# A change to a kernel

A Trainium2 kernel in raw Bass. Each change is traced through the code before it is run; then its result is given, and at the end why.

## The inputs

From the reference program:

~~~python
kernel_name = 'mk_early_fusion_d1_tok_img1024_r4_052d98'
~~~

The reference program's inputs, by name, type and shape:

~~~text
x: float32 [64, 3, 96, 96]
txt: float32 [64, 77, 256]
L0_tok_pixel_masks: float32 [4, 1, 168, 168]
L0_tok_conv_w: float32 [256, 3, 14, 14]
L0_tok_class_emb: float32 [256]
L0_tok_la_ln_q_g: float32 [256]
L0_tok_la_ln_q_b: float32 [256]
L0_tok_la_wq: float32 [256, 256]
L0_tok_la_ln_kv_g: float32 [256]
L0_tok_la_ln_kv_b: float32 [256]
L0_tok_la_wkv: float32 [256, 512]
L0_tok_la_proj_w: float32 [256, 256]
L0_tok_la_proj_b: float32 [256]
L0_tok_ga_ln_q_g: float32 [256]
L0_tok_ga_ln_q_b: float32 [256]
L0_tok_ga_wq: float32 [256, 256]
L0_tok_ga_ln_kv_g: float32 [256]
L0_tok_ga_ln_kv_b: float32 [256]
L0_tok_ga_wkv: float32 [256, 512]
L0_tok_ga_proj_w: float32 [256, 256]
L0_tok_ga_proj_b: float32 [256]
L0_tok_mod_w: float32 [256, 256]
L0_tok_mod_b: float32 [256]
L0_attn_ln_g: float32 [256]
L0_attn_ln_b: float32 [256]
L0_attn_w_qkv: float32 [256, 768]
L0_attn_b_qkv: float32 [768]
L0_attn_w_rel: float32 [16, 16]
L0_attn_w_out: float32 [256, 256]
L0_attn_b_out: float32 [256]
L0_ffn_expert_weights: float32 [2048, 2]
L0_ffn_expert_indices: int32 [2048, 2]
L0_ffn_w1_A: float32 [512, 256]
L0_ffn_w1_B: float32 [512, 1024]
L0_ffn_w2_A: float32 [512, 1024]
L0_ffn_w2_B: float32 [512, 256]
~~~

## The kernel

This version passes the check below. Parts that the changes do not touch are left out, as marked.

~~~python
from contextlib import ExitStack
import math
# ... lines 3 to 9 stand in the diff
NB, CIN, IMG = 64, 3, 96
C = 256
PS, CS, WIN = 14, 3, 2
NW = CS * CS
HW = WIN * WIN
TXT, T = 77, 82
H8, DH8 = 8, 32
NH, HD = 16, 16
HG, NT = 4, 4
GW = HG * T
NE, RANK, FF, TOPK = 8, 64, 1024, 2
NTOK = 2048
NTILE = 39
NSLOT = 48
EPS = 1e-5
PIX = CIN * PS * PS
# ... lines 26 to 32 stand in the diff
        self.nc, self.ctx, self.made = nc, ctx, {}
    def __getitem__(self, name):
        if name not in self.made:
            self.made[name] = self.ctx.enter_context(self.nc.semaphore(name))
        return self.made[name]
def row(ap, parts):
    return ap.rearrange("(a n) -> a n", a=1).to_broadcast([parts, ap.shape[0]])
def tokenizer_block(nc, ctx, S, I, R, A, L, big, pout, cout, ident_all, banks):
    NN = NTOK // 128 * TOPK
# ... lines 42 to 56 left out
    rs_order += [[("q", 1, 0)], [("lg", 1, 0)]]
    rs_count = {item: n + 1 for n, group in enumerate(rs_order) for item in group}
    v_count = {item: 1 + sum(it[0] == "kv" for it in items[:n]) for n, item in enumerate(items) if item[0] == "kv"}
# ... lines 60 to 67 stand in the diff
     sg, sgx, sgs, sgr, sel, gaggT, wgs, bs, pe) = (L[name] for name in LATE)
    kv_half = [A["qk"][:].rearrange("p k n -> p (k n)")[:, 0:NW * 2 * C].rearrange("p (n c) -> p n c", c=2 * C), L["kv"]]
    kv = kv_half[0]
    cwT = sb("cwT", [PCH, 5, C])
    red = sb("red", [128, 2, C])
    wq = sb("wq", [128, 2, C]); wkv = sb("wkv", [128, 2, 2 * C])
    gwq = sb("gwq", [128, 2, C])
    early = sb("early", [128, 4 * 4 * T])
    shiftb = early[:, 0:1024].rearrange("p (k c n) -> p k c n", k=4, c=2)
    bq_row = early[:, 1024:1024 + C]
    gbq_row = sb("gbq_row", [128, C])
    pj_row = sb("pj_row", [128, C]); gpj_row = sb("gpj_row", [HB, C])
# ... lines 80 to 86 stand in the diff
    hit, total, upto, rank, more = (kv[:, k, 0:NE * NN].rearrange("p (e n) -> p e n", e=NE) for k in range(5))
    ntile = sb("ntile", [128, NE]); tend = sb("tend", [128, NE]); base = sb("base", [128, NE]); one8 = sb("one8", [128, NE])
# ... lines 89 to 95 stand in the diff
    def shift(k):
        return cols[:, 4 * k + 2:4 * k + 4]
    def stat_of(item):
        kind, h, k = item
        return {"kv": 10 * h + 1 + k, "q": 10 * h, "lg": 20 + h, "gq": 22}[kind]
# ... lines 101 to 104 left out
    def sync(sp):
        sp.dma_start(cwT[:], I["conv_rows"]).then_inc(S["conv_in"], 16)
        for k, (lo, hi) in enumerate(GROUPS):
            if k == 2:
                sp.dma_start(ei[:], I["ff_expert_indices"]).then_inc(S["r_in"], 16)
                sp.dma_start(ew[:], I["ff_expert_weights"]).then_inc(S["r_in"], 16)
                sp.dma_start(steps[:], I["steps"]).then_inc(S["r_in"], 16)
                sp.dma_start(upper[:], I["upper"]).then_inc(S["r_in"], 16)
                sp.dma_start(keep[:], I["keep"]).then_inc(S["r_in"], 16)
            if k == 3:
# ... lines 115 to 122 stand in the diff
            sp.dma_start(patches[:, lo:hi, :, :], I["patches"][:, lo:hi, :, :]).then_inc(S["img_in%d" % k], 16)
        sp.dma_start(wqkv[:], I["at_w_qkv"].rearrange("(c p) n -> p c n", p=128)).then_inc(S["wqkv_in"], 16)
        sp.dma_start(gwq[:], I["ga_wq"].rearrange("(c p) n -> p c n", p=128)).then_inc(S["gaw_in"], 16)
        sp.dma_start(gwkv[:], I["ga_wkv"].rearrange("(c p) n -> p c n", p=128)).then_inc(S["gaw_in"], 16)
        for name, tile in (("la_proj_w", wpj), ("mod_w", wmod), ("ga_proj_w", gwpj)):
            sp.dma_start(tile[:], I[name].rearrange("(c p) n -> p c n", p=128)).then_inc(S["prw_in"], 16)
        sp.dma_start(pj_row[:], row(I["la_proj_b"], 128)).then_inc(S["prw_in"], 16)
        sp.dma_start(mod_row[:], row(I["mod_b"], 128)).then_inc(S["prw_in"], 16)
        sp.dma_start(gpj_row[:], row(I["ga_proj_b"], HB)).then_inc(S["prw_in"], 16)
        sp.dma_start(sel[:], I["sel"]).then_inc(S["prw_in"], 16)
        sp.dma_start(A["wout"][:], I["at_w_out"].rearrange("(c p) n -> p c n", p=128)).then_inc(S["a_w_in"], 16)
        sp.dma_start(A["out_row"][:], row(I["at_b_out"], 128)).then_inc(S["a_w_in"], 16)
        for name in ("qrel", "kt0", "kt1", "wrel", "own"):
            sp.dma_start(A[name][:], I[name]).then_inc(S["a_w_in"], 16)
        sp.dma_start(fused[:, HW + 1:T, :], I["txt"]).then_inc(S["txt_in"], 16)
        sp.wait_ge(S["zero_row"], 1)
        sp.dma_start(R["slot_rows"].rearrange("(j p) c -> p j c", p=128),
                     A["xh"][:, 0, :].bitcast(U16).unsqueeze(1).to_broadcast([128, NTILE, 2 * C])).then_inc(S["rows_set"], 16)
# ... lines 141 to 148 left out
        for k, (lo, hi) in enumerate(H_LOADS[:NFIRST]):
            sp.dma_start(H[:, lo:hi, :], R["fused"][128 * lo:128 * hi, :].rearrange("(n p) c -> p n c", p=128)).then_inc(S["h_in%d" % k], 16)
    def gpsimd(pool):
        pool.memset(mhalf[:], -0.5).then_inc(S["mhalf_set"], 1)
        pool.memset(A["vs"][:], 1.0)
        pool.memset(A["xh"][:, 0, :], 0.0).then_inc(S["zero_row"], 1)
# ... lines 155 to 165 left out
                pool.wait_ge(S["red_sum"], 8 * h + k - 1)
            pool.tensor_tensor(red[:, h, :], pe[:, 0, :] if k == 1 else red[:, h, :], pe[:, k, :], ALU.add).then_inc(S["red_sum"], 1)
        def residual(h):
# ... lines 169 to 178 stand in the diff
            pool.tensor_scalar(rst3, A["mv6"][:, n:n + 3, 1], 1.0 + EPS, EPS * EPS, ALU.mult, ALU.add).then_inc(S["a_var"], 3)
            pool.wait_ge(S["a_var"], n + 3)
            pool.tensor_tensor(rst3, rst3, mhalf[:], ALU.pow).then_inc(S["a_rst"], 3)
        def prepare(n):
            pool.wait_ge(S["a_rst"], 6)
            pool.wait_ge(S["xT_done"], n - 2)
            pool.tensor_scalar(A["xh"][:, n % 3, :], H[:, n, :], A["mv6"][:, n, 0:1], A["rst6"][:, n:n + 1], ALU.subtract, ALU.mult).then_inc(S["xh_ready"], 1)
        rstd(0)
        for k in range(1, NW):
            add_patch(0, k)
            if k % 3 == 2:
# ... lines 190 to 198 stand in the diff
            add_patch(1, k)
            if k == 2:
                rstd(5)
            if k == 5:
                rstd(6)
# ... lines 204 to 210 stand in the diff
        prepare(4)
        prepare(5)
    def tensor(te):
        def keep_busy(room, n):
            for _ in range(n):
                te.matmul(room[:, 0:128], ones[:], ones[:], start=True, stop=True)
# ... lines 217 to 246 left out
        def project(n):
            kind = items[n][0]
# ... lines 249 to 261 left out
            lo = C if kind == "lg" else 0
# ... lines 263 to 285 left out
        def quarter(k):
# ... lines 287 to 296 left out
            for c in range(2):
                mm = te.matmul(quarter_room(k), wqkv[:, c, 128 * k:128 * k + 128], A["hT"][:, c, 0:4 * T],
                               start=(c == 0), stop=(c == 1))
            mm.then_inc(S["qk_done"], 1)
        def out_row():
            te.wait_ge(S["bvb_ready"], 1)
            te.wait_ge(S["a_w_in"], 16 * 7)
            te.wait_ge(S["tail_act"], 4)
# ... lines 305 to 310 stand in the diff
            for c in range(2):
                mm = te.transpose(PS8[4][:, c * 128:c * 128 + 128], agg[:, c * 128:c * 128 + 128], ident_all[:])
# ... lines 313 to 344 left out
        for n in range(6):
            conv(n)
            if n == 1:
# ... lines 348 to 350 left out
                te.matmul(PS8[5][:, NE * NN:2 * NE * NN], ones[:], hit.rearrange("p e n -> p (e n)"), start=True, stop=True).then_inc(S["r_ps"], 1)
# ... lines 352 to 359 left out
        for n in range(10):
# ... lines 361 to 369 left out
            if n == 8:
# ... lines 371 to 373 left out
                        mm = te.matmul(PS8[5][:, j:j + 1], wqkv[:, c, 128 * j:128 * j + 128], cols[:, 18 + c:19 + c],
                                       start=(c == 0), stop=(c == 1))
# ... lines 376 to 381 stand in the diff
        local_out(0)
        project(10)
# ... lines 384 to 411 left out
    def scalar(act):
# ... lines 413 to 479 left out
        for n in range(11, 22):
# ... lines 481 to 483 left out
            if n == 12:
                act.wait_ge(S["bias_ps"], 1)
                for c in range(2):
                    ins = act.activation(wqkv[:, c, :], wqkv[:, c, :], ACT.Copy, scale=cols[:, 16 + c:17 + c])
                ins.then_inc(S["wqkv_scaled"], 1)
            if n == 13:
                global_exponent(0)
            if n == 14:
                act.wait_ge(S["bias_read"], 1)
                act.activation(A["bvb"][:], cols[:, 24:26].unsqueeze(2).to_broadcast([128, 2, 128]), ACT.Copy).then_inc(S["bvb_ready"], 1)
            if n == 16:
                copy_gaggT(0)
            if n == 17:
                act.wait_ge(S["a_w_in"], 16 * 7)
                act.wait_ge(S["a_step"], 2)
                for a in range(2):
                    for t in range(2):
                        act.activation(A["qadd"][:, a, t, :], A["qrel"][:, a, :], ACT.Identity, bias=A["bown"][:, a, t:t + 1])
                        ins = act.activation(A["kadd"][:, a, t, :], A["kt0"][:, a, :], ACT.Identity, bias=A["bown"][:, a, 2 + t:3 + t],
                                             scale=A["wrel"][:, a, t, 0:1])
                ins.then_inc(S["kadd_half"], 1)
        for n in range(3):
            copy_token(n)
    def vector(v):
        def rchain(ins):
            rchain.n += 1
            ins.then_inc(S["r_step"], 1)
            v.wait_ge(S["r_step"], rchain.n)
        rchain.n = 0
        v.memset(ones[:], 1.0).then_inc(S["ones_set"], 1)
# ... lines 514 to 517 left out
        rchain(v.tensor_tensor(ok[:], ec[:], ef[:], ALU.is_equal))
        v.tensor_tensor(R["weight"][:], ok[:], ew[:], ALU.mult)
        for e in range(NE):
            ins = v.tensor_scalar(hit[:, e, :], ec[:], float(e), None, ALU.is_equal)
        ins.then_inc(S["r_hit"], 1)
        v.wait_ge(S["r_ps"], 1)
        rchain(v.tensor_copy(total, PS8[5][:, NE * NN:2 * NE * NN].rearrange("p (e n) -> p e n", e=NE)))
# ... lines 525 to 535 stand in the diff
        rchain(v.tensor_tensor(base[:], tend[:], ntile[:], ALU.subtract))
        rchain(v.tensor_scalar(base[:], base[:], 128.0, None, ALU.mult))
        rchain(v.tensor_tensor(rank, upto, total, ALU.subtract))
        rchain(v.tensor_tensor(rank, rank, PS8[5][:, 0:NE * NN].rearrange("p (e n) -> p e n", e=NE), ALU.add))
        v.sem_inc(S["r_ps_read"], 1)
        rchain(v.tensor_tensor(rank, rank, base[:].unsqueeze(2).to_broadcast([128, NE, NN]), ALU.add))
        rchain(v.tensor_tensor(rank, rank, hit, ALU.mult))
        rchain(v.tensor_reduce(pos[:], rank.rearrange("p e n -> p n e"), X, ALU.add))
# ... lines 544 to 553 stand in the diff
            v.wait_ge(S["tk_step"], chain.n)
        chain.n = 0
        def statistics(item, src):
            k = stat_of(item)
            chain(v.bn_stats(stats[:, k, :], src))
# ... lines 559 to 567 left out
        def normalise(n):
            kind, h, k = items[n]
# ... lines 570 to 575 left out
        def consume(n):
            kind, h, k = items[n]
# ... lines 578 to 589 left out
        def dots(h, k):
            part = kv_half[h]
            chain(v.tensor_tensor(part[:, k, 0:C], part[:, k, 0:C], qv[:], ALU.mult))
            chain(v.tensor_reduce(sc[:, k, :], part[:, k, 0:C].rearrange("p (h d) -> p h d", h=H8), X, ALU.add))
        def softmax_shift():
            chain(v.tensor_scalar(sc[:], sc[:], float(C) ** -0.5, None, ALU.mult))
            chain(v.tensor_reduce(sx[:], sc[:].rearrange("p n h -> p h n"), X, ALU.max))
            v.tensor_tensor(sc[:], sc[:], sx[:].unsqueeze(1).to_broadcast([128, NW, H8]), ALU.subtract).then_inc(S["sc_shifted"], 1)
# ... lines 598 to 606 left out
        def token_stats(n):
            v.wait_ge(S["h_in%d" % sum(n >= lo for lo, _ in H_LOADS[1:])], 16)
# ... lines 609 to 611 left out
        def normal_stats(n):
            v.wait_ge(S["h_in%d" % sum(n >= lo for lo, _ in H_LOADS[1:])], 16)
# ... lines 614 to 620 left out
            v.tensor_scalar(A["xh"][:, n, :], H[:, n, :], A["mv6"][:, n, 0:1], A["rst6"][:, n:n + 1],
                            ALU.subtract, ALU.mult).then_inc(S["xh_ready"], 1)
        def read_quarter(k):
# ... lines 624 to 627 left out
            for a in range(2):
                ins = v.scalar_tensor_tensor(out=dst[:, 0, a, t, :].rearrange("p (b t) -> p b t", b=4),
# ... lines 630 to 632 left out
            ins.then_inc(S["psQ_dve"], 1)
# ... lines 634 to 648 left out
        def global_shift(h):
            s3 = sg[:].rearrange("p (w b) -> p w b", w=HW)
            chain(v.tensor_reduce(sgx[:], s3.rearrange("p w b -> p b w"), X, ALU.max))
            v.tensor_tensor(s3, s3, sgx[:].unsqueeze(1).to_broadcast([H8, HW, HB]), ALU.subtract).then_inc(S["sg_shifted"], 1)
        def global_divide(h):
# ... lines 654 to 657 left out
            v.tensor_tensor(s3, s3, sgr[:].unsqueeze(1).to_broadcast([H8, HW, HB]), ALU.mult).then_inc(S["sg_ready"], 1)
        def global_weigh(h):
            v.wait_ge(S["tail_ps"], 7 * h + 5)
            g3 = gv[:].rearrange("p (h d) -> p h d", h=H8)
            v.tensor_tensor(g3, g3, PS8[4][:, 0:H8].unsqueeze(2).to_broadcast([128, H8, DH8]), ALU.mult).then_inc(S["prodg_ready"], 1)
# ... lines 663 to 667 left out
        for k in range(4):
            v.tensor_copy(shiftb[:, k, :, :], shift(k).unsqueeze(2).to_broadcast([128, 2, 128])).then_inc(S["shiftb_ready"], 1)
# ... lines 670 to 677 left out
        normalise(1)
        mean_patch(0)
        for n in range(10):
# ... lines 681 to 686 stand in the diff
                v.wait_ge(S["shift_ps"], 2)
                v.tensor_copy(gbq_row[:], PS8[4][:, 0:C]).then_inc(S["shift_rows"], 1)
# ... lines 689 to 697 left out
        softmax_divide(0)
        weigh(0)
        patch_stats(11)
        patch_stats(12)
        window_sum(0)
        v.wait_ge(S["shift_rows"], 4)
        normalise(10)
        patch_stats(13)
        patch_stats(14)
        v.wait_ge(S["prw_in"], 16 * 7)
# ... lines 708 to 714 left out
        chain(v.tensor_tensor(wg1[:], gwkv[:, :, 0:C], gq[:].unsqueeze(1).to_broadcast([128, 2, C]), ALU.mult))
        chain(v.tensor_reduce(wgs0[:], wg1[:].rearrange("p c (h d) -> p c h d", h=H8), X, ALU.add))
        patch_stats(17)
        normalise(12)
        chain(v.tensor_scalar(wgs0[:], wgs0[:], float(C) ** -0.5, None, ALU.mult))
        v.sem_inc(S["wgs_ready"], 1)
        for c in range(2):
# ... lines 722 to 727 stand in the diff
                patch_row(0)
            if n + 2 < 22:
# ... lines 730 to 741 left out
            if n == 15:
# ... lines 743 to 745 left out
                v.tensor_scalar(A["ownq"][:], A["own"][:], float(HD) ** -0.5, None, ALU.mult).then_inc(S["a_step"], 1)
                global_weigh(0)
                v.wait_ge(S["a_step"], 1)
                for a in range(2):
                    v.tensor_scalar(A["bown"][:, a, 0:2], cols[:, 20:22], A["ownq"][:, a:a + 1], None, ALU.mult)
                    ins = v.tensor_scalar(A["bown"][:, a, 2:4], cols[:, 22:24], A["own"][:, a:a + 1], None, ALU.mult)
                ins.then_inc(S["a_step"], 1)
# ... lines 753 to 756 left out
            if n == 18:
                v.wait_ge(S["kadd_half"], 1)
                for a in range(2):
                    for t in range(2):
                        ins = v.scalar_tensor_tensor(out=A["kadd"][:, a, t, :], in0=A["kt1"][:, a, :], scalar=A["wrel"][:, a, t, 1:2],
                                                     in1=A["kadd"][:, a, t, :], op0=ALU.mult, op1=ALU.add)
                ins.then_inc(S["a_step"], 1)
# ... lines 764 to 780 left out
def late_space(room, big):
    taken = [0]
    def part(parts, *shape):
# ... lines 784 to 791 left out
    L = {"agg": part(128, C), "aggT": part(128, 2, 128), "loutT": part(128, 2, 128), "lout": part(128, 2, C),
# ... lines 793 to 801 left out
def attention_space(sb):
    QT = 4 * T
    A = {"cols": sb("cols", [128, 26]), "wqkv": sb("wqkv", [128, 2, 3 * C]), "mhalf": sb("mhalf", [128, 3]),
         "wout": sb("wout", [128, 2, C]), "out_row": sb("out_row", [128, C]), "bvb": sb("bvb", [128, 2, 128]),
         "qrel": sb("qrel", [128, 2, T]), "kt0": sb("kt0", [128, 2, T]), "kt1": sb("kt1", [128, 2, T]),
         "wrel": sb("wrel", [128, 2, 2, 2]), "own": sb("own", [128, 2]), "ownq": sb("ownq", [128, 2]), "bown": sb("bown", [128, 2, 4]),
# ... lines 808 to 814 stand in the diff
LATE_END = 18
def attention_and_experts(nc, ctx, S, I, R, A, L, W, H, pc, ident_all, out, banks, old):
    NTL = NB * T // 128
    NQ = NB // 4
    QT = 4 * T
    RH, RA, RV = 1024, 512, 3
    tiles_of = [(QT * (q + 1) - 1) // 128 for q in range(NQ)]
# ... lines 822 to 856 left out
    by_dve = {use: 1 + sum(u[0] == "qk" for u in uses[:k]) for k, use in enumerate(uses) if use[0] == "qk"}
    def sb(name, shape, dt=F32):
        return ctx.enter_context(nc.sbuf_tensor(name, shape, dt))
    wqkv, wout, out_row, mhalf = A["wqkv"], A["wout"], A["out_row"], A["mhalf"]
    wv = wqkv[:, :, 2 * C:3 * C]
    own, ownq, qadd, kadd = A["own"], A["ownq"], A["qadd"], A["kadd"]
# ... lines 863 to 869 stand in the diff
    attT = old["wkv"]
    po = old["gwq"]
    NX, NN = NTOK // 128, NTOK // 128 * TOPK
    fx = old["wq"]; est = sb("e_stats", [128, 6]); emv = sb("e_mv", [128, 2, 2]); ers = sb("e_rs", [128, 2])
    RING = 4
    psS, psQ = banks[:, 0:HG, :], banks[:, HG:HG + RING, :]
# ... lines 876 to 880 left out
    WA, WB = W["WA"], W["WB"]
# ... lines 882 to 917 left out
    def sync(sp):
        def load_tokens(k):
            lo, hi = H_LOADS[NFIRST + k]
            if k >= 2:
                sp.wait_ge(S["h_late%d" % (k % 2)], 16 * (k // 2))
            sp.dma_start(H[:, lo:hi, :], R["fused"][128 * lo:128 * hi, :].rearrange("(n p) c -> p n c", p=128)).then_inc(S["h_late%d" % (k % 2)], 16)
        def load(b):
# ... lines 925 to 936 left out
            if b % 2 == 1 and 25 <= b < 25 + 2 * NE:
                e = (b - 25) // 2
                sp.dma_start(W["WA"][:, e, :], I["wa"][:, e, :]).then_inc(S["f_w_in"], 16)
                sp.dma_start(W["WB"][:, e, :], I["wb"][:, e, :]).then_inc(S["f_w_in"], 16)
        def turn_pair(p):
            if p < 2:
                for k in range(2):
                    sp.wait_ge(S["fx_sent%d" % k], 16 * NX // 2 * TOPK)
# ... lines 945 to 950 left out
            for h in halves(p):
                j = 2 * p + h
                sp.dma_start_transpose(xT_planes(p)[:, h, :, :], R["slot_rows"][128 * j:128 * j + 128, :]).then_inc(S["pair_turned%d" % (p % 2)], 16)
# ... lines 954 to 961 left out
        def send_shares(m):
# ... lines 963 to 965 left out
            sp.dma_start(R["shares"].rearrange("(p i) -> p i", i=PIECE), den[:]).then_inc(S["rden_out"], 16)
# ... lines 967 to 972 left out
        def send_values(n):
            sp.wait_ge(S["psQ_act"], by_act["val", n])
            sp.dma_start(R["values"][128 * n:128 * n + 128, :], vs[:, n % RV, :, :].rearrange("p h e -> p (h e)")).then_inc(S["vals_sent%d" % (n % 4)], 16)
        def load_values(b):
# ... lines 977 to 980 left out
            for lo, hi in value_parts(b):
                sp.dma_start(vv[lo:hi, b % 4, :, :].rearrange("p h e -> p (h e)"), R["values"][T * b + lo:T * b + hi, :]).then_inc(S["v_in%d" % (b % 4)], 16)
        def store(n):
            sp.wait_ge(S["res_ready"], n + 1)
            if n >= NX + 4:
                sp.wait_ge(S["res_sent%d" % (n % 4)], 16 * (R["sent"](n) - 1))
# ... lines 987 to 1028 left out
        for n in range(NB * T // 128 - 4, NB * T // 128):
            sp.wait_ge(S["res_sent%d" % (n % 4)], 16 * R["sent"](n))
        for u in range(U):
            sp.wait_ge(S["y_sent%d" % u], 16 * len(range(u, NTILE, U)))
        rows = R["rows"][0:NTOK * TOPK, :].rearrange("(n p k) c -> p n k c", p=128, k=TOPK)
        for n in range(0, NX, 2):
            sp.dma_start(yg_two(n), rows[:, n:n + 2, :, :]).then_inc(S["yg_in%d" % (n // 2)], 16)
# ... lines 1036 to 1039 left out
    def gpsimd(pool):
        def weigh_windows(lo, hi):
            vals = L["kv"][:, lo:hi, C:2 * C].rearrange("p n (h d) -> p n h d", h=H8)
            pool.wait_ge(S["sc_divided"], 1)
            pool.tensor_tensor(vals, vals, L["sc"][:, lo:hi, :].unsqueeze(3).to_broadcast([128, hi - lo, H8, DH8]), ALU.mult).then_inc(S["weighed"], 1)
        def add_windows(step):
            vals = L["kv"][:, :, C:2 * C]
            pool.wait_ge(S["weighed"], 3 + step)
            if step == 0:
                ins = pool.tensor_tensor(vals[:, 0:4, :], vals[:, 0:4, :], vals[:, 4:8, :], ALU.add)
            elif step == 1:
                ins = pool.tensor_tensor(vals[:, 0:2, :], vals[:, 0:2, :], vals[:, 2:4, :], ALU.add)
            elif step == 2:
                ins = pool.tensor_tensor(vals[:, 0, :], vals[:, 0, :], vals[:, 1, :], ALU.add)
            else:
                ins = pool.tensor_tensor(L["agg"], vals[:, 0, :], vals[:, 8, :], ALU.add)
            ins.then_inc(S["weighed"], 1)
# ... lines 1057 to 1093 left out
        def place_rows(n, k):
# ... lines 1095 to 1097 left out
            pool.indirect_dma_start(out=R["slot_rows"], out_offset=bass.IndirectOffsetOnAxis(R["slot_of"][:, TOPK * n + k:TOPK * n + k + 1], 0),
                                    in_=planes[:, n % 2, :, :].rearrange("p k n -> p (k n)"), in_offset=None).then_inc(S["fx_sent%d" % (n % 2)], 16)
# ... lines 1100 to 1102 left out
        for b in range(NB + 1):
# ... lines 1104 to 1109 left out
                add_windows(2)
            if b == 8:
                add_windows(3)
# ... lines 1113 to 1121 stand in the diff
                if n not in early:
                    prepare(n)
            for n in projected(b - 6):
# ... lines 1125 to 1130 left out
                    normalise(n)
            for n in projected(b - 6):
                if n < NX:
# ... lines 1134 to 1140 stand in the diff
        for n in range(NTL - 3, NTL):
            add_row(n)
        for p in range(NPAIR):
# ... lines 1144 to 1148 left out
    def tensor(te):
# ... lines 1150 to 1187 left out
        def qk(q, j):
# ... lines 1189 to 1204 left out
        def scores(b):
            te.wait_ge(S["psQ_dve"], by_dve["qk", 4 * (b // 4) + 3])
            te.wait_ge(S["shifted"], 2 * b)
            par, cols = b // 4 % 2, slice(T * (b % 4), T * (b % 4) + T)
            for t in range(2):
                for a in range(2):
                    s = (2 * t + a) * T
                    for g in range(HG):
                        rows = slice(32 * g, 32 * g + 32)
# ... lines 1214 to 1222 left out
        def weigh(b):
# ... lines 1224 to 1226 left out
            for t in range(2):
                for a in range(2):
                    for g in range(HG):
                        lo = 2 * T * a + T * t
# ... lines 1231 to 1291 left out
        def low(p):
# ... lines 1293 to 1306 left out
        def hidden(p):
# ... lines 1308 to 1313 left out
            for f in range(NF):
                for h in halves(p):
                    rows = slice(RANK * h, RANK * h + RANK)
# ... lines 1317 to 1332 left out
        def result(p):
# ... lines 1334 to 1338 left out
            for h in halves(p):
                rows = slice(RANK * h, RANK * h + RANK)
# ... lines 1341 to 1389 left out
    def scalar(act):
        def copy_xT(n):
            act.wait_ge(S["xT_done"], n + 1)
            gone, a = n - RH // 128, 128 * n % RH
            if gone >= 0:
                act.wait_ge(S["val_done"], gone + 1)
                act.wait_ge(S["qk_done"], 4 * ((128 * gone + 127) // QT + 1))
# ... lines 1397 to 1424 left out
        def split(n):
            act.wait_ge(S["fx_normed"], n + 1)
            if n >= 2:
                act.wait_ge(S["fx_sent%d" % (n % 2)], 16 * (n // 2) * TOPK)
# ... lines 1429 to 1439 left out
        def copy_t1(p):
# ... lines 1441 to 1443 left out
            if p == 0:
                act.wait_ge(S["fx_sent0"], 16 * NX // 2 * TOPK)
                act.wait_ge(S["fx_sent1"], 16 * NX // 2 * TOPK)
            room = bank(("low", 0)) if p == 0 else psT1
            act.activation(t1T[used(p), p % 2, :], room[used(p), 0:128], ACT.Copy).then_inc(S["t1_ready"], 1)
        def gelu(p, part):
            n = len(halves(p))
            act.wait_ge(S["h_ps"], 2 * p + part + 1)
# ... lines 1452 to 1535 left out
        for n in range(NX):
            if n % 2 == 0:
                act.wait_ge(S["yg_in%d" % (n // 2)], 16)
            act.activation(yg(n, 1), yg(n, 1), ACT.Copy,
                           scale=R["weight"][:, 2 * n + 1:2 * n + 2]).then_inc(S["second_weighed"], 1)
    def vector(v):
# ... lines 1542 to 1552 left out
        def read_qk(q, j):
# ... lines 1554 to 1557 left out
            for a in range(2):
                ins = v.scalar_tensor_tensor(out=dst[:, q % 2, a, t, :].rearrange("p (b t) -> p b t", b=4),
# ... lines 1560 to 1562 left out
            ins.then_inc(S["psQ_dve"], 1)
        def shift(b, half):
# ... lines 1565 to 1570 left out
            v.tensor_tensor(prob[:, b % 2, 2 * half:2 * half + 2, :, :], s4,
                            mx[:, half, :, :].unsqueeze(3).to_broadcast([T, 2, 4, T]), ALU.subtract).then_inc(S["shifted"], 1)
# ... lines 1573 to 1582 left out
        def divide(m):
# ... lines 1584 to 1589 left out
            for a, lo, size in pieces(2 * T * m, 2 * T, RA):
                ins = v.tensor_tensor(attT[:, :, a:a + size], both[:, :, lo:lo + size], share[:, :, lo:lo + size], ALU.mult)
            ins.then_inc(S["attT_ready"], 1)
        def experts(p):
            return [v.value_load(texp[0:1, 2 * p + h:2 * p + h + 1], min_val=0, max_val=NE - 1) for h in halves(p)]
        def own_wa(p, owners):
            if p >= 2:
                v.wait_ge(S["t2_ps"], p - 1)
            for h, e in enumerate(owners):
                ins = v.tensor_copy(wa[:, p % 2, h, :], WA[:, bass.ds(e, 1), :].rearrange("p a c -> p (a c)"))
            ins.then_inc(S["wa_ready"], 1)
        def own_wb(p, owners):
            if p >= 2:
                v.wait_ge(S["y_ps"], p - 1)
            for h, e in enumerate(owners):
                for part in range(2):
                    ins = v.tensor_copy(wb[RANK * h:RANK * h + RANK, p % 2, 640 * part:640 * part + 640],
                                        WB[RANK * part:RANK * part + RANK, bass.ds(e, 1), :].rearrange("p a c -> p (a c)"))
            ins.then_inc(S["wb_ready"], 1)
        def copy_t2(p):
# ... lines 1610 to 1612 left out
            if p == 0:
                v.wait_ge(S["fx_sent0"], 16 * NX // 2 * TOPK)
                v.wait_ge(S["fx_sent1"], 16 * NX // 2 * TOPK)
            v.tensor_copy(t2[used(p), p % 2, :], psT2[used(p), 0:128]).then_inc(S["t2_ready"], 1)
        def own_step(ins):
            own_step.n += 1
            ins.then_inc(S["late_step"], 1)
            v.wait_ge(S["late_step"], own_step.n)
        own_step.n = 0
        def late(b):
# ... lines 1623 to 1628 left out
            if b == 1:
                own_step(v.tensor_scalar(sc, sc, float(C) ** -0.5, None, ALU.mult))
                own_step(v.tensor_reduce(L["sx"], sc.rearrange("p n h -> p h n"), X, ALU.max))
                v.tensor_tensor(sc, sc, L["sx"].unsqueeze(1).to_broadcast([128, NW, H8]), ALU.subtract).then_inc(S["sc_shifted"], 1)
            if b == 2:
# ... lines 1634 to 1636 left out
                v.tensor_tensor(sc, sc, L["rsum"].unsqueeze(1).to_broadcast([128, NW, H8]), ALU.mult).then_inc(S["sc_divided"], 1)
# ... lines 1638 to 1649 left out
            if b == 13:
# ... lines 1651 to 1654 left out
                v.tensor_tensor(s3, s3, L["sgx"].unsqueeze(1).to_broadcast([H8, HW, HB]), ALU.subtract).then_inc(S["sg_shifted"], 1)
            if b == 14:
# ... lines 1657 to 1659 left out
                v.tensor_tensor(s3, s3, L["sgr"].unsqueeze(1).to_broadcast([H8, HW, HB]), ALU.mult).then_inc(S["sg_ready"], 1)
            if b == 15:
# ... lines 1662 to 1664 left out
                v.tensor_tensor(g3, g3, bank(("shares", 0))[:, 0:H8].unsqueeze(2).to_broadcast([128, H8, DH8]), ALU.mult).then_inc(S["prodg_ready"], 1)
# ... lines 1666 to 1670 left out
        for b in range(NB):
# ... lines 1672 to 1688 left out
            if b == NB - 1:
                v.wait_ge(S["f_w_in"], 32 * NE)
# ... lines 1691 to 1721 left out
def shape_constants():
# ... lines 1723 to 1727 left out
    own = np.zeros((128, 2), np.float32)
    for a in range(2):
        for g in range(HG):
            mine, lo = 32 * g + HD * a, 32 * g + HD * (1 - a)
            own[mine:mine + HD, a] = 1.0
            qrel[lo:lo + half, a], qrel[lo + half:lo + HD, a] = sin, cos
            kt0[lo:lo + half, a], kt1[lo:lo + half, a] = cos, sin
# ... lines 1735 to 1746 stand in the diff
def patch_rows(x):
    s = CS * PS
    a = np.asarray(x)[:, :, :WIN * s, :WIN * s].reshape(2, NB // 2, CIN, WIN, CS, PS, WIN, CS, PS)
    a = a.transpose(2, 5, 8, 0, 4, 7, 3, 6, 1).reshape(PIX, 2 * NW, 128)
    a = np.concatenate([a, np.zeros((5 * PCH - PIX, 2 * NW, 128), a.dtype)])
# ... lines 1752 to 1759 left out
def relative_rows(w_rel):
    half = HD // 2
    laid = np.zeros((128, 2, 2, 2), np.float32)
    for a in range(2):
        for g in range(HG):
            for k in range(2):
                lo = 32 * g + HD * (1 - a) + half * k
                for t in range(2):
                    for par in range(2):
                        laid[lo:lo + half, a, t, par] = w_rel[par::2, 8 * t + 2 * g + a]
    return laid
def build(nc, I, out):
# ... lines 1772 to 1779 stand in the diff
             "sent": lambda n: n // 4 - NTOK // 128 // 4 + 1,
             "fused": nc.dram_tensor("fused_rows", (NB * T, C), F32, kind="Internal").ap(),
# ... lines 1782 to 1789 stand in the diff
                return front.enter_context(nc.sbuf_tensor(name, shape, dt))
            A = attention_space(sb)
            big = front.enter_context(nc.sbuf_tensor("big", [128, 18 * 5 * 128], F32))
            H = big[:, 0:NB * T // 128 * C].rearrange("p (n c) -> p n c", c=C)
            pc = front.enter_context(nc.sbuf_tensor("pc", [128, 4, C], F32))
            pout, cout = pc[:, 0:2, :], pc[0:NB // 2, 2:4, :]
            room = front.enter_context(nc.sbuf_tensor("ex_weights", [128, 2 * NE * 640], F32))
            L = late_space(room, big)
# ... lines 1798 to 1823 left out
def kernel(**inputs):
# ... lines 1825 to 1827 left out
    arrays, I = {}, {}
    def give(name, a):
        a = np.ascontiguousarray(a)
        arrays["in_" + name] = a
        I[name] = nc.dram_tensor("in_" + name, a.shape, mybir.dt.from_np(a.dtype), kind="ExternalInput").ap()
# ... lines 1833 to 1853 left out
~~~

## The check

Each version is built for the chip and then run in the instruction-level simulator with its race detector on. The run must end, and the outputs must be finite and agree with the reference within bounds. A version can fail by a data race, a semaphore race, a deadlock, NaN or inf, wrong values, a read of memory that it has not written, or a refusal by the build. The simulator fills memory that was never written with NaN and refuses most reads of bytes that still belong to an earlier tile.

## Change 1, to the kernel above

~~~diff
--- before.py
+++ after.py
@@ -3,7 +3,7 @@
 import numpy as np
 import concourse.bass as bass
 from concourse import mybir
-F32, I32, U16 = mybir.dt.float32, mybir.dt.int32, mybir.dt.uint16
+F32, BF16, I32, U16 = mybir.dt.float32, mybir.dt.bfloat16, mybir.dt.int32, mybir.dt.uint16
 ALU = mybir.AluOpType
 ACT = mybir.ActivationFunctionType
 X = mybir.AxisListType.X
@@ -26,7 +26,6 @@
 PCH = 128
 H_LOADS = ((0, 3), (3, 6), (6, 20)) + tuple((n, min(n + 2, 41)) for n in range(20, 41, 2))
 NFIRST = 3
-NFRONT = 22
 NEARLY = 2
 class Semaphores:
     def __init__(self, nc, ctx):
@@ -60,8 +59,6 @@
     def sb(name, shape, dt=F32):
         return ctx.enter_context(nc.sbuf_tensor(name, shape, dt))
     wqkv, cols, mhalf = A["wqkv"], A["cols"], A["mhalf"]
-    addri, entry = R["addri"], R["entry"]
-    slots = R["list"].rearrange("p j -> (p j)").rearrange("(n a) -> n a", a=1)
     patches = big[0:PCH, 0:18 * 5 * 128].rearrange("p (n q t) -> p n q t", n=18, q=5)
     H = big[:, 0:NB * T // 128 * C].rearrange("p (n c) -> p n c", c=C)
     (agg, aggT, loutT, lout, wpj, wmod, gwkv, gwpj, gv, mod_row, gbv_row, cls_row, bkv_row, xn, xT, qv, sc, sx, ssum, rsum, stats, mv, rs,
@@ -80,7 +77,7 @@
     cls = sb("cls", [128, C])
     gq = sb("gq", [128, C]); wg1 = sb("wg1", [128, 2, C]); wgs0 = sb("wgs0", [128, 2, H8])
     PS8 = [banks[:, k, :] for k in range(8)]
-    upper = sb("upper", [128, 128]); ones = sb("r_ones", [128, 128]); steps = sb("steps", [128, NSLOT + NN])
+    upper = sb("upper", [128, 128]); ones = sb("r_ones", [128, 128]); steps = sb("steps", [128, 128 + 3 * NN + NTILE])
     keep = sb("keep", [128, NE, NN])
     ei = sb("ei", [128, NN], I32); ef = sb("ef", [128, NN]); ec = sb("ec", [128, NN]); ew = sb("ew", [128, NN])
     ok = sb("ok", [128, NN])
@@ -89,7 +86,14 @@
     past = sb("past", [128, NSLOT, NE]); tef = sb("tef", [128, NSLOT])
     pos = sb("pos", [128, NN]); posi = R["slot_of"]
     ti = sb("ti", [128, NN], I32); pi = sb("pi", [128, NN], I32); tf = sb("tf", [128, NN]); pf = sb("pf", [128, NN])
-    addr = sb("addr", [128, NN])
+    at_place = A["hT"][:].rearrange("p c t -> p (c t)").bitcast(BF16).rearrange("p (n q) -> p n q", n=NN)
+    spread = A["prob_all"][:].bitcast(BF16)
+    at_tile = spread[:, 0:NN * NTILE].rearrange("p (n t) -> p n t", n=NN)
+    named = spread[:, NN * NTILE:3 * NN * NTILE].rearrange("p (n k t) -> p n k t", n=NN, k=2)
+    count128, rows128, low_part, high_part, spare = (steps[:, lo:hi] for lo, hi in
+                                                     ((0, 128), (128, 128 + NN), (128 + NN, 128 + 2 * NN), (128 + 2 * NN, 128 + 3 * NN),
+                                                      (128 + 3 * NN, 128 + 3 * NN + NTILE)))
+    filled = sb("filled", [128, NTILE]); vacant = sb("vacant", [128, NTILE])
     fused = R["fused"].rearrange("(b t) c -> b t c", t=T)
     def gain(k, c):
         return cols[:, 4 * k + c:4 * k + c + 1]
@@ -115,8 +119,6 @@
                 sp.dma_start(ident_all[:], I["ident"]).then_inc(S["ident_in"], 16)
                 sp.dma_start(cols[:], I["cols"]).then_inc(S["ident_in"], 16)
                 sp.dma_start(cls[:], row(I["class_emb"], 128)).then_inc(S["ident_in"], 16)
-                sp.dma_start(entry[:], I["entry"]).then_inc(S["r_entry"], 16)
-                sp.dma_start(R["list"], I["unfilled"]).then_inc(S["r_entry"], 16)
             if k == 4:
                 sp.dma_start(wq[:], I["la_wq"].rearrange("(c p) n -> p c n", p=128)).then_inc(S["law_in"], 16)
                 sp.dma_start(wkv[:], I["la_wkv"].rearrange("(c p) n -> p c n", p=128)).then_inc(S["law_in"], 16)
@@ -169,10 +171,16 @@
             pool.wait_ge(S["prw_in"], 16 * 7)
             pool.wait_ge(S["red_ready"], h + 1)
             pool.tensor_tensor(lout[:, h, :], red[:, h, :], pj_row[:], ALU.add).then_inc(S["res_row"], 1)
-        def list_entries(lo, hi):
-            for k in range(lo, hi):
-                pool.indirect_dma_start(out=slots, out_offset=bass.IndirectOffsetOnAxis(addri[:, k:k + 1], 0),
-                                        in_=entry[:, k:k + 1], in_offset=None).then_inc(S["r_listed"], 16)
+        def name_entries(step):
+            pool.wait_ge(S["r_place"], 2)
+            if step == 0:
+                ins = pool.tensor_tensor(at_tile, tf[:].unsqueeze(2).to_broadcast([128, NN, NTILE]),
+                                         count128[:, 0:NTILE].unsqueeze(1).to_broadcast([128, NN, NTILE]), ALU.is_equal)
+            else:
+                pool.wait_ge(S["r_named"], 1)
+                part = high_part if step == 1 else low_part
+                ins = pool.tensor_tensor(named[:, :, step - 1, :], at_tile, part.unsqueeze(2).to_broadcast([128, NN, NTILE]), ALU.mult)
+            ins.then_inc(S["r_named"], 1)
         def three_rst(n):
             rst3 = A["rst6"][:, n:n + 3]
             pool.wait_ge(S["a_mv_ready"], n + 3)
@@ -190,9 +198,8 @@
                 rstd(1 + k // 3)
         rstd(4)
         residual(0)
-        pool.wait_ge(S["r_entry"], 32)
-        pool.wait_ge(S["r_addr"], 1)
-        list_entries(0, NFRONT)
+        for step in range(3):
+            name_entries(step)
         for k in range(1, NW):
             if k == 8:
                 rstd(7)
@@ -204,7 +211,6 @@
         rstd(8)
         rstd(9)
         residual(1)
-        list_entries(NFRONT, NN)
         three_rst(0)
         three_rst(3)
         prepare(3)
@@ -305,6 +311,13 @@
             for c in range(2):
                 mm = te.matmul(PS8[5][:, 0:C], A["bvb"][:, c, :], A["wout"][:, c, :], start=(c == 0), stop=(c == 1))
             mm.then_inc(S["out_row_ps"], 1)
+        def list_slots():
+            te.wait_ge(S["r_named"], 3)
+            te.wait_ge(S["r_placed"], 4)
+            for k in range(NN):
+                mm = te.matmul(PS8[5][:, C:C + 2 * NTILE], at_place[:, k, :], named[:, k, :, :].rearrange("p k t -> p (k t)"),
+                               start=(k == 0), stop=(k == NN - 1))
+            mm.then_inc(S["r_list_ps"], 1)
         def turn_agg(h):
             te.wait_ge(S["agg_ready"], h + 1)
             te.wait_ge(S["shift_rows"], 4)
@@ -376,6 +389,7 @@
                 mm.then_inc(S["bias_ps"], 1)
         for n in range(9, 16):
             conv(n)
+        list_slots()
         turn_agg(0)
         xnT(10)
         conv(16)
@@ -525,11 +539,11 @@
         rchain(v.tensor_tensor_scan(upto.rearrange("p e n -> p (e n)"), keep[:].rearrange("p e n -> p (e n)"),
                                    total.rearrange("p e n -> p (e n)"), 0.0, ALU.mult, ALU.add))
         rchain(v.tensor_tensor(more, upto[:, :, NN - 1:NN].to_broadcast([128, NE, NN]),
-                              steps[:, NSLOT:].unsqueeze(1).to_broadcast([128, NE, NN]), ALU.is_gt))
+                              rows128.unsqueeze(1).to_broadcast([128, NE, NN]), ALU.is_gt))
         rchain(v.tensor_reduce(ntile[:], more, X, ALU.add))
         rchain(v.tensor_tensor_scan(tend[:], one8[:], ntile[:], 0.0, ALU.mult, ALU.add))
         rchain(v.tensor_tensor(past[:], tend[:].unsqueeze(1).to_broadcast([128, NSLOT, NE]),
-                              steps[:, 0:NSLOT].unsqueeze(2).to_broadcast([128, NSLOT, NE]), ALU.is_le))
+                              count128[:, 0:NSLOT].unsqueeze(2).to_broadcast([128, NSLOT, NE]), ALU.is_le))
         rchain(v.tensor_reduce(tef[:], past[:], X, ALU.add))
         rchain(v.tensor_scalar(tef[:], tef[:], float(NE - 1), None, ALU.min))
         rchain(v.tensor_copy(R["tile_expert"][:], tef[:]))
@@ -544,10 +558,24 @@
         rchain(v.tensor_copy(posi[:], pos[:]))
         v.tensor_scalar(ti[:], posi[:], 7, None, ALU.logical_shift_right)
         rchain(v.tensor_scalar(pi[:], posi[:], 127, None, ALU.bitwise_and))
-        v.tensor_copy(tf[:], ti[:])
-        rchain(v.tensor_copy(pf[:], pi[:]))
-        rchain(v.scalar_tensor_tensor(out=addr[:], in0=pf[:], scalar=float(NSLOT), in1=tf[:], op0=ALU.mult, op1=ALU.add))
-        v.tensor_copy(addri[:], addr[:]).then_inc(S["r_addr"], 1)
+        v.tensor_copy(tf[:], ti[:]).then_inc(S["r_place"], 1)
+        v.tensor_copy(pf[:], pi[:]).then_inc(S["r_place"], 1)
+        def place_entries(part):
+            lo, hi = NN // 4 * part, NN // 4 * (part + 1)
+            if part == 0:
+                v.wait_ge(S["r_place"], 2)
+            v.tensor_tensor(at_place[:, lo:hi, :], pf[:, lo:hi].unsqueeze(2).to_broadcast([128, hi - lo, 128]),
+                            count128.unsqueeze(1).to_broadcast([128, hi - lo, 128]), ALU.is_equal).then_inc(S["r_placed"], 1)
+        def write_list():
+            high, low = (PS8[5][:, C + k * NTILE:C + (k + 1) * NTILE] for k in range(2))
+            v.wait_ge(S["r_list_ps"], 1)
+            v.tensor_scalar(vacant[:], high, 0.0, None, ALU.is_equal).then_inc(S["r_list_step"], 1)
+            v.tensor_scalar(filled[:], high, 256.0, -256.0, ALU.mult, ALU.add).then_inc(S["r_list_step"], 1)
+            v.wait_ge(S["r_list_step"], 2)
+            v.tensor_tensor(vacant[:], vacant[:], spare, ALU.mult).then_inc(S["r_list_step"], 1)
+            v.tensor_tensor(filled[:], filled[:], low, ALU.add).then_inc(S["r_list_step"], 1)
+            v.wait_ge(S["r_list_step"], 4)
+            v.tensor_tensor(R["slot_entry"][:, 0:NTILE], filled[:], vacant[:], ALU.add).then_inc(S["r_list"], 1)
         def chain(ins):
             chain.n += 1
             ins.then_inc(S["tk_step"], 1)
@@ -681,6 +709,8 @@
             if n + 2 < 10:
                 normalise(n + 2)
             consume(n)
+            if 2 <= n < 6:
+                place_entries(n - 2)
             if n >= 3:
                 dots(0, n - 3)
             if n == 8:
@@ -722,6 +752,7 @@
             ins = v.tensor_scalar(wgs[:, c, :], wgs0[:, c, :], gain(3, c), None, ALU.mult)
         ins.then_inc(S["wgs_ready"], 1)
         mean_patch(1)
+        write_list()
         for n in range(11, 22):
             if n == 11:
                 consume(n)
@@ -808,7 +839,7 @@
          "qadd": sb("qadd", [128, 2, 2, T]), "kadd": sb("kadd", [128, 2, 2, T]),
          "stats": sb("a_stats", [128, 2, 6]), "mv": sb("a_mv", [128, 4, 2]), "rst": sb("a_rst", [128, 4]),
          "mv6": sb("a_mv6", [128, 6, 2]), "rst6": sb("a_rst6", [128, 6]),
-         "vs": sb("vs", [128, 3, NH, 32]), "xh": sb("xh", [128, 3, C]), "hT": sb("hT", [128, 2, 1024]), "qk": sb("qk_space", [128, 2, 8 * QT])}
+         "vs": sb("vs", [128, 3, NH, 32]), "xh": sb("xh", [128, 3, C]), "prob_all": sb("prob", [128, 2 * HG * 4 * T]), "hT": sb("hT", [128, 2, 1024]), "qk": sb("qk_space", [128, 2, 8 * QT])}
     A["qT"], A["kT"] = (A["qk"][:, k, :].rearrange("p (r a t n) -> p r a t n", r=2, a=2, t=2) for k in range(2))
     return A
 LATE_USES = (("agg", 9), ("local", 10), ("lout", 11), ("patch", 12), ("norm", 12), ("logits", 13), ("shares", 15), ("pooled", 16), ("class", 17))
@@ -863,7 +894,7 @@
     stats, mv, rst, xh, hT, qT, kT = A["stats"], A["mv"], A["rst"], A["xh"], A["hT"], A["qT"], A["kT"]
     vs = A["vs"]; vv = sb("vv", [VROWS, 4, NH, 32])
     mx = sb("mx", [T, 2, 2, 4])
-    prob_all = sb("prob", [128, 2 * HG * 4 * T])
+    prob_all = A["prob_all"]
     prob = prob_all[0:T, :].rearrange("p (r g s t) -> p r g s t", r=2, g=HG, s=4); probT = sb("probT", [T, 2, HG, 4, T])
     SLOTS, PIECE = 4, T // 2
     sums = old["early"][:].rearrange("p (m k n t) -> p m k n t", m=2, k=4, n=2); den = sb("den", [4 * NH, PIECE]); share = sb("share", [128, 2, 2 * T])
@@ -1113,9 +1144,6 @@
                 add_value_row()
             if b == 11:
                 late_rstd()
-            if b == 2:
-                pool.wait_ge(S["r_listed"], 16 * NN)
-                pool.dma_start(R["slot_entry"][:], R["list"]).then_inc(S["r_list_in"], 16)
             for n in projected(b - 1):
                 add_project(n)
             for n in turned(b + 1):
@@ -1134,7 +1162,7 @@
                     place_rows(n, 1)
         def scatter(j):
             if j == 0:
-                pool.wait_ge(S["r_list_in"], 16)
+                pool.wait_ge(S["r_list"], 1)
             pool.wait_ge(S["y_ready"], j // 2 + 1)
             pool.indirect_dma_start(out=R["rows"], out_offset=bass.IndirectOffsetOnAxis(R["slot_entry"][:, j:j + 1], 0),
                                     in_=yv[:, j % 4, :], in_offset=None).then_inc(S["y_sent%d" % (j % 4)], 16)
@@ -1735,12 +1763,13 @@
             kt0[lo + half:lo + HD, a], kt1[lo + half:lo + HD, a] = -sin, cos
     nn = NTOK // 128 * TOPK
     n, k = np.arange(nn) // TOPK, np.arange(nn) % TOPK
-    entry = ((n * 128 + np.arange(128)[:, None]) * TOPK + k).astype(np.int32)
-    unfilled = (NTOK * TOPK + np.arange(NSLOT) * 128 + np.arange(128)[:, None]).astype(np.int32)
-    steps = np.concatenate([np.arange(NSLOT), 128 * np.arange(nn)]).astype(np.float32)
+    lanes = np.arange(128)[:, None]
+    spare = NTOK * TOPK + np.arange(NTILE) * 128 + lanes + 128 * TOPK
+    steps = np.concatenate([np.tile(np.concatenate([np.arange(128), 128 * np.arange(nn)]), (128, 1)), TOPK * lanes + k,
+                            np.tile(1 + n, (128, 1)), spare], axis=1).astype(np.float32)
     keep = np.ones((NE, nn), np.float32)
     keep[:, 0] = 0
-    return {"entry": entry, "unfilled": unfilled, "steps": np.tile(steps, (128, 1)), "keep": np.tile(keep, (128, 1, 1)),
+    return {"steps": steps, "keep": np.tile(keep, (128, 1, 1)),
             "upper": np.triu(np.ones((128, 128), np.float32), 1), "ident": np.eye(128, dtype=np.float32),
             "sel": np.tile(np.eye(NB // 2, dtype=np.float32), (HW, 1)), "qrel": qrel, "kt0": kt0, "kt1": kt1,
             "own": own}
@@ -1772,8 +1801,7 @@
     with ExitStack() as ctx:
         S = Semaphores(nc, ctx)
         ident_all = ctx.enter_context(nc.sbuf_tensor("ident_all", [128, 128], F32))
-        R = {"list": nc.dram_tensor("slot_list", (128, NSLOT), I32, kind="Internal").ap(),
-             "rows": nc.dram_tensor("entry_rows", (NTOK * TOPK + NSLOT * 128, C), F32, kind="Internal").ap(),
+        R = {"rows": nc.dram_tensor("entry_rows", (NTOK * TOPK + NSLOT * 128, C), F32, kind="Internal").ap(),
              "shares": nc.dram_tensor("shares", (2 * NH * T,), F32, kind="Internal").ap(),
              "values": nc.dram_tensor("value_rows", (NB * T, 32 * NH), F32, kind="Internal").ap(),
              "slot_rows": nc.dram_tensor("slot_rows", (NTILE * 128, 2 * C), U16, kind="Internal").ap(),
@@ -1782,8 +1810,6 @@
              "weight": ctx.enter_context(nc.sbuf_tensor("entry_weight", [128, NTOK // 128 * TOPK], F32)),
              "tile_expert": ctx.enter_context(nc.sbuf_tensor("tile_expert", [128, NSLOT], I32)),
              "slot_entry": ctx.enter_context(nc.sbuf_tensor("slot_entry", [128, NSLOT], I32)),
-             "addri": ctx.enter_context(nc.sbuf_tensor("addri", [128, NTOK // 128 * TOPK], I32)),
-             "entry": ctx.enter_context(nc.sbuf_tensor("entry", [128, NTOK // 128 * TOPK], I32)),
              "slot_of": ctx.enter_context(nc.sbuf_tensor("slot_of", [128, NTOK // 128 * TOPK], I32))}
         with ExitStack() as front:
             def sb(name, shape, dt=F32):
~~~

### Trace

1. Hunks in order.
   - `BF16` is added and `NFRONT` removed. The `addri`, `entry` and `slots` names and the `addr` tile go.
   - `steps` grows to 128 + 3·32 + 39 = 263 columns.
   - `at_place` views `hT` as bf16. `at_tile` and `named` view `prob_all` as bf16. `filled` and `vacant` are new.
   - Two sync DMAs on `r_entry` go.
   - Pool: `list_entries` becomes `name_entries` (waits `r_place`, increments `r_named`).
   - PE: `list_slots` writes `PS8[5][:, 256:334]` and increments `r_list_ps`.
   - DVE: `steps` slices are renamed; `tf` and `pf` increment `r_place`; `place_entries` (`r_placed`) and `write_list` (`r_list_step`, `r_list`) are added.
   - `prob` moves into `attention_space`. The late Pool load of the list goes, and `scatter` waits `r_list`.
   - Host constants are rebuilt; DRAM `slot_list` and two SBUF tiles go.

2. Shapes. NN = 16·2 = 32. `hT` has 2·1024 fp32, which is 4096 bf16 = 32·128, so `at_place` fits exactly. `prob_all` has 2·4·4·82 = 2624 fp32 = 5248 bf16; the views take 3·32·39 = 3744, with `at_tile` in 0:1248 and `named` in 1248:3744. The host `steps` is 160 + 32 + 32 + 39 = 263 columns, in the order count, rows, low, high, spare. That matches the slice bounds.

3. Do the values survive bf16? The high part is 1+n, at most 16. The low part is 2·lane + k, at most 255. Both are integers of at most eight significant bits, and the comparisons give 0 or 1. Each slot (tile t, place q) has at most one entry, so the fp32 sum over 32 matmuls has one nonzero term.
   - For entry n=15, lane 127, k=1: high 16, low 255; `filled` = 4096−256+255 = 4095 = (15·128+127)·2+1.
   - For n=0, lane 0, k=0: high 1, low 0, giving 0, and `vacant` is 0 because high is not 0.
   - For an empty slot: −256 + (4096+128t+q+256) = 4096+128t+q, the old `unfilled` value.
   
   `named` index 0 is written in step 1 from `high_part`, and `write_list` takes its first 39 columns as `high`. The arithmetic is exact.

4. Operand legality. `list_slots` has a bf16 [128,128] stationary and a bf16 [128,78] moving operand, with fp32 output inside one bank. Pool touches only SBUF. Each DVE instruction in `write_list` has at most one PSUM input. The low-precision outputs come from compares and products, not additive reductions. `slot_entry` is written as int32 from integers below 2^24, columns 0:39. Scatter indexes j over the tiles, and NTILE is 39.

5. Is everything written before it is read? `steps` is loaded on `r_in`, whose five transfers are unchanged. The DVE routing reads it before `r_place`, so Pool's wait carries that order. `tf` is read by Pool after `r_place` reaches 2. `place_entries(0)` waits 2 too; parts 1 to 3 follow it. `at_tile` is waited for with `r_named` ≥ 1 before `named`. PE waits `r_named` 3 and `r_placed` 4, all the increments of each.
   
   `r_list_step` goes 1,2 then 3,4, with waits at 2 and 4 on the engine that increments it, so no other increment can satisfy them early. The in-place updates of `vacant` and `filled` come after the wait for 2.

6. Who next overwrites the borrowed memory? `hT` is filled by `copy_token` at the end of the ACT program, from token transposes. The attention-side copy waits `xT_done`; the early copy's body is left out. Those PE transposes come after `list_slots`, and the Trainium skill's TensorE page says matmuls start and complete in program order, so their increments imply the list matmuls have read `at_place`. `prob` is first written by DVE `shift`, after `scores` on PE, again later in that order.

7. Can PE, Pool and DVE wait in a circle? PE stops at `list_slots` after conv 9 to 15. Pool reaches `name_entries` after `rstd(4)` and `residual(0)`. `residual(0)` needs `red_ready` 1 from `mean_patch(0)`, which precedes DVE's ten-trip loop. What statistics `rstd(4)` needs lies in the omitted `rs_order` lines. Conv 9 to 15 would feed `patch_stats(9)` to `patch_stats(15)`, and group 4 is likely the statistic of `mean_patch(0)`, available before `list_slots`. DVE issues all `place_entries` in trips 2 to 5. `write_list` waits only on PE work placed before `turn_agg(0)`. No cycle is found in the printed lines.

8. PSUM bank 5. The routing matmuls used columns 0:512, and DVE finished reading them before `r_place`. The first list matmul clears the bank's bits but not its data, so the bias columns 0 onward stay and no group is left open there. Could DVE read the bias while PE writes the list? The read line is omitted. ACT waits `bias_read` at trip 14 and DVE uses `cols[:, 20:22]` at trip 15, which suggests a read inside the 11 to 21 loop, after `write_list`; that would be ordered by `r_list_ps`. On the other side, `out_row` waits `bvb_ready`, which follows `bias_read`, so it would come after the DVE list reads. The rooms of convolutions and `keep_busy` are not printed.

9. Removed blocks. `r_entry`, `r_addr`, `r_listed` and `r_list_in` lose their producers; every printed wait on them goes as well. `scatter(0)` now waits `r_list` 1, and later scatters follow on Pool.

10. Space. `prob` moves earlier, adding 10,496 bytes during the tokenizer. If tokenizer tiles stay live into attention, as the uses of `old` suggest, that move changes no peak. The rest is +732 +312 −384 = 660 bytes per partition. The printed tiles come to about 211,000 of about 212,800 bytes with both phases live. That is tight, so a build refusal stays possible.

11. Forecast: no certain fault is found. The riskiest new access is `list_slots` writing bank 5 beside DVE reads; `v.wait_ge(S["r_list_ps"], 1)` closes the list's own reads. The omitted bias read and tight space leave doubt, but a pass is expected.

Verdict before the run: it passes the check (chance of passing: 77 in 100).

### Result

The version was refused by the build.

~~~text
AssertionError: tensor_tensor on nc.gpsimd: is_equal with in0 dt.float32, in1 dt.float32 and out dt.bfloat16 has no Pool-engine datapath: with a floating-point out the Pool engine runs only pow, or add, subtract and mult on floating-point inputs (neuron-cc: NCC_IBIR766 "the Pool engine only supports pow/add/subtract/mult for float TensorTensor", or NCC_IXCG966 / NCC_IXCG083 when in0 is a 32- or 64-bit integer); use nc.vector.tensor_tensor
  line 1834, in build: @block.gpsimd
  line 1836, in _: first[1](pool)
  line 202, in gpsimd: name_entries(step)
  line 177, in name_entries: ins = pool.tensor_tensor(at_tile, tf[:].unsqueeze(2).to_broadcast([128, NN, NTILE]),
~~~

## Trying a fix

The message refuses `pool.tensor_tensor(at_tile, ...)` in `name_entries(0)`: `is_equal` with fp32 inputs and a bf16 output. For a `tensor_tensor` with a floating-point output, Pool runs only `pow`, or `add`, `subtract` and `mult` on floating-point inputs. The change put this comparison on Pool; its two `named` products use `mult` and may stay. DVE has to make the comparison after `tf` lands and supply the first `r_named` increment. Directly after the `pf` copy it waits on no other engine. A build with only that mended ran out of semaphores at `first_added`: the change drops four names (`r_entry`, `r_addr`, `r_listed`, `r_list_in`) and adds six. `r_place` and `r_list_step` only order DVE once Pool waits on `r_named`, so `rchain` and its `r_step` can replace both, restoring the old number.

~~~diff
--- before.py
+++ after.py
@@ -173,13 +173,7 @@
             pool.tensor_tensor(lout[:, h, :], red[:, h, :], pj_row[:], ALU.add).then_inc(S["res_row"], 1)
         def name_entries(step):
-            pool.wait_ge(S["r_place"], 2)
-            if step == 0:
-                ins = pool.tensor_tensor(at_tile, tf[:].unsqueeze(2).to_broadcast([128, NN, NTILE]),
-                                         count128[:, 0:NTILE].unsqueeze(1).to_broadcast([128, NN, NTILE]), ALU.is_equal)
-            else:
-                pool.wait_ge(S["r_named"], 1)
-                part = high_part if step == 1 else low_part
-                ins = pool.tensor_tensor(named[:, :, step - 1, :], at_tile, part.unsqueeze(2).to_broadcast([128, NN, NTILE]), ALU.mult)
-            ins.then_inc(S["r_named"], 1)
+            pool.wait_ge(S["r_named"], 1)
+            part = high_part if step == 0 else low_part
+            pool.tensor_tensor(named[:, :, step, :], at_tile, part.unsqueeze(2).to_broadcast([128, NN, NTILE]), ALU.mult).then_inc(S["r_named"], 1)
         def three_rst(n):
             rst3 = A["rst6"][:, n:n + 3]
@@ -199,5 +193,5 @@
         rstd(4)
         residual(0)
-        for step in range(3):
+        for step in range(2):
             name_entries(step)
         for k in range(1, NW):
@@ -559,10 +553,10 @@
         v.tensor_scalar(ti[:], posi[:], 7, None, ALU.logical_shift_right)
         rchain(v.tensor_scalar(pi[:], posi[:], 127, None, ALU.bitwise_and))
-        v.tensor_copy(tf[:], ti[:]).then_inc(S["r_place"], 1)
-        v.tensor_copy(pf[:], pi[:]).then_inc(S["r_place"], 1)
+        v.tensor_copy(tf[:], ti[:])
+        rchain(v.tensor_copy(pf[:], pi[:]))
+        v.tensor_tensor(at_tile, tf[:].unsqueeze(2).to_broadcast([128, NN, NTILE]),
+                        count128[:, 0:NTILE].unsqueeze(1).to_broadcast([128, NN, NTILE]), ALU.is_equal).then_inc(S["r_named"], 1)
         def place_entries(part):
             lo, hi = NN // 4 * part, NN // 4 * (part + 1)
-            if part == 0:
-                v.wait_ge(S["r_place"], 2)
             v.tensor_tensor(at_place[:, lo:hi, :], pf[:, lo:hi].unsqueeze(2).to_broadcast([128, hi - lo, 128]),
                             count128.unsqueeze(1).to_broadcast([128, hi - lo, 128]), ALU.is_equal).then_inc(S["r_placed"], 1)
@@ -570,10 +564,8 @@
             high, low = (PS8[5][:, C + k * NTILE:C + (k + 1) * NTILE] for k in range(2))
             v.wait_ge(S["r_list_ps"], 1)
-            v.tensor_scalar(vacant[:], high, 0.0, None, ALU.is_equal).then_inc(S["r_list_step"], 1)
-            v.tensor_scalar(filled[:], high, 256.0, -256.0, ALU.mult, ALU.add).then_inc(S["r_list_step"], 1)
-            v.wait_ge(S["r_list_step"], 2)
-            v.tensor_tensor(vacant[:], vacant[:], spare, ALU.mult).then_inc(S["r_list_step"], 1)
-            v.tensor_tensor(filled[:], filled[:], low, ALU.add).then_inc(S["r_list_step"], 1)
-            v.wait_ge(S["r_list_step"], 4)
+            v.tensor_scalar(vacant[:], high, 0.0, None, ALU.is_equal)
+            rchain(v.tensor_scalar(filled[:], high, 256.0, -256.0, ALU.mult, ALU.add))
+            v.tensor_tensor(vacant[:], vacant[:], spare, ALU.mult)
+            rchain(v.tensor_tensor(filled[:], filled[:], low, ALU.add))
             v.tensor_tensor(R["slot_entry"][:, 0:NTILE], filled[:], vacant[:], ALU.add).then_inc(S["r_list"], 1)
         def chain(ins):
~~~

No Pool comparison remains. DVE brings `r_named` to 1 and Pool's products bring it to 3, the count PE waits for. Four new semaphore names stand against four removed, so the number that fitted before fits again. `rchain` after the second of two copies follows the existing `ti` and `pi` pattern. No tile grows and no wait circle is added. Bank 5 traffic in left-out lines stays the main risk; a pass is likely. Chance of passing: 84 in 100.

The patched version failed with a data race.

~~~text
PsumBankConflict: PSUM bank conflict (core 0): DVE READ(banks) and the earlier PE WRITE(banks) both use PSUM bank 5, partitions 0-31, and nothing orders them: the earlier instruction is PE instruction #249 and engine DVE is only synchronized with PE instructions through #237. Two engines may not access one 2048-byte PSUM bank within the same 32-partition quadrant at the same time, reads included and whether or not their bytes overlap (here partitions 0-127 on PE and 0-127 on DVE): the bank is one single-ported RAM per partition and the hardware does not arbitrate. On trn2 the NEFF runs to completion and NRT reports TRAINIUM_NC_ERROR_TYPE_PSUM_COLLISION (NRT_EXEC_COMPLETED_WITH_ERR, code 1004), a colliding read can return corrupted data and a colliding Activation or DVE write is mostly dropped; measured for every pairing of a PE write, an Activation read or write and a DVE read or write in one block, clean across quadrants and across banks. Order the two with a semaphore wait, or put them on different banks. (neuron-cc's scheduler fences such pairs, in a pass concourse does not run; T
~~~

### A second try, on top of the first

The Pool refusal and the semaphore shortage are gone; a fault they hid now shows. The message, cut at its end, names a DVE read and PE write #249 in bank 5, with DVE synchronized only through #237. The message, cut at its end, aside, the change put `list_slots` in `PS8[5]`, which still holds the bias sums, and nothing printed makes PE wait for `bias_read`. Waiting for it could close a circle. `turn_agg(0)` already writes `PS8[4]` safely after `agg_ready` 1 and `shift_rows` 4, so the list can stand there, in columns 256:334, after those waits. PE must then wait for `r_list` before the transposes. `write_list` must therefore move ahead of `patch_stats(17)`, which likely needs convolutions issued after `turn_agg(0)`; the place after `patch_stats(14)` serves.

~~~diff
--- before.py
+++ after.py
@@ -307,10 +307,13 @@
             mm.then_inc(S["out_row_ps"], 1)
         def list_slots():
+            te.wait_ge(S["agg_ready"], 1)
+            te.wait_ge(S["shift_rows"], 4)
             te.wait_ge(S["r_named"], 3)
             te.wait_ge(S["r_placed"], 4)
             for k in range(NN):
-                mm = te.matmul(PS8[5][:, C:C + 2 * NTILE], at_place[:, k, :], named[:, k, :, :].rearrange("p k t -> p (k t)"),
+                mm = te.matmul(PS8[4][:, C:C + 2 * NTILE], at_place[:, k, :], named[:, k, :, :].rearrange("p k t -> p (k t)"),
                                start=(k == 0), stop=(k == NN - 1))
             mm.then_inc(S["r_list_ps"], 1)
+            te.wait_ge(S["r_list"], 1)
         def turn_agg(h):
             te.wait_ge(S["agg_ready"], h + 1)
@@ -562,5 +565,5 @@
                             count128.unsqueeze(1).to_broadcast([128, hi - lo, 128]), ALU.is_equal).then_inc(S["r_placed"], 1)
         def write_list():
-            high, low = (PS8[5][:, C + k * NTILE:C + (k + 1) * NTILE] for k in range(2))
+            high, low = (PS8[4][:, C + k * NTILE:C + (k + 1) * NTILE] for k in range(2))
             v.wait_ge(S["r_list_ps"], 1)
             v.tensor_scalar(vacant[:], high, 0.0, None, ALU.is_equal)
@@ -727,4 +730,5 @@
         patch_stats(13)
         patch_stats(14)
+        write_list()
         v.wait_ge(S["prw_in"], 16 * 7)
         v.tensor_tensor(cls_row[:], cls[0:HB, :], gpj_row[:], ALU.add)
@@ -745,5 +749,4 @@
         ins.then_inc(S["wgs_ready"], 1)
         mean_patch(1)
-        write_list()
         for n in range(11, 22):
             if n == 11:
~~~

Bank 5 loses its new writer and reader. In bank 4 the list matmuls follow the waits that already guard the transposes, and PE writes nothing more until `r_list` says DVE has read. No tile or semaphore is added. The new risk is a wait circle: DVE stops after `patch_stats(14)` until PE has issued `conv(15)` and the list, so a left-out release for `conv(15)` further on in DVE would deadlock. A pass is likelier than not. Chance of passing: 77 in 100.

The patched version passed the check.

The run confirms that the build accepts the DVE compare and the bank 4 list, and that the outputs agree; the patched version was not run on a chip. It cures the fault. PE now also waits for `r_list` before `turn_agg(0)`. "nothing printed makes PE wait for `bias_read`" is too wide: `out_row` does, through `bvb_ready`. The need of `patch_stats(17)` for convolutions after `turn_agg(0)` is a guess at left-out lines, which this pass does not prove.

## Why change 1 failed

The message supplies the rule that decides the refusal, Pool's short list of operations for a floating-point output. Before the change the rule was met: Pool placed the list by indirect DMA, and its printed tensor operations were add, subtract, mult and pow on floats. The two products left on Pool are within it.

The second fault has another rule. The Trainium skill's PSUM page has it too: accesses by two engines to one bank and quadrant need an order, even at different columns. Disjoint columns for the list and the bias sums are therefore no protection. Before the change the list was built in DRAM and took no PSUM bank, so these lines needed no such order. The wait on `r_list_ps` puts `write_list` after the list matmuls. It orders neither a DVE read issued before that wait nor a PE write issued after the list. The message's PE #249 is in `patch_out(0)`, issued after the list, so the conflict was the second of these two.

On a chip. The build refuses this version, so no program exists and nothing reaches a chip.

The trace in hindsight. Step 4 went wrong. For Pool it tested only the memory, "Pool touches only SBUF", and never asked whether Pool can run `is_equal` into a floating-point output. Its remark on "compares and products" concerned precision and named no engine.

Step 8 looked at bank 5 but leaned on a guess that the bias read follows `write_list`, and of PE's later writes there it checked only `out_row`. Step 11 then said that the wait on `r_list_ps` "closes the list's own reads", though it orders no PE write issued after the list. It had ranked `list_slots` as the riskiest new access, and the first try's run did meet a conflict in bank 5, though the build refused the Pool compare before any bank was reached.

Step 9 matched the removed semaphores to their waits but did not count names: four go and six come. Step 10's "about 211,000" shows no sum and supports nothing; its 660 is right, and the patched version, which adds no tile, builds. Step 3's arithmetic recounts correctly.

To carry over. When a change puts elementwise work on Pool, check each operation together with its input and output dtypes against what Pool can run: a `tensor_tensor` compare such as `is_equal` with a floating-point output is refused, while mult on floating-point inputs is accepted. When it adds a PSUM use, order it against every other engine's access to the same bank and quadrant, before and after, whatever the columns.
